# Tidying of the decoder layer program: the Vector engine's schedule of routing steps between expert chunks, plus wrapped and re-indented lines

A Trainium2 kernel in raw Bass, reviewed for correctness before it was run.

## The reference

~~~python
import numpy as np
import jax
import jax.numpy as jnp
def _softmax(x, axis=-1):
    return jax.nn.softmax(x, axis=axis)
def _gelu(x):
    return jax.nn.gelu(x, approximate=True)
def _silu(x):
    return jax.nn.silu(x)
def _sigmoid(x):
    return jax.nn.sigmoid(x)
def _layernorm(x, axis=-1, eps=1e-05):
    m = jnp.mean(x, axis=axis, keepdims=True)
    v = jnp.var(x, axis=axis, keepdims=True)
    return (x - m) / jnp.sqrt(v + eps)
def _scatter_add(tgt, idx, src, axis=0):
    return tgt.at[idx].add(src)
def _segment_sum(src, seg, n):
    return jax.ops.segment_sum(src, seg, n)
kernel_name = 'mk_decoder_postln_d1_seqx_r8_f50fb1'
def setup_inputs(seed: int=0):
    np.random.seed(seed)
    _w = jnp.asarray
    def _rec_inputs():
        import jax
        import jax.numpy as jnp
        _rk = jax.random.key(seed)
        x = 7.22e-05 + 1 * jax.random.normal(jax.random.fold_in(_rk, 1), (32, 64, 256), jnp.float32)
        _lenS = 64 - jax.random.randint(jax.random.fold_in(_rk, 7), (32,), 0, max(1, 64 // 4) + 1, jnp.int32)
        _lenS2 = 64 - jax.random.randint(jax.random.fold_in(_rk, 8), (32,), 0, max(1, 64 // 4) + 1, jnp.int32)
        _ctx_512P = jax.random.normal(jax.random.fold_in(_rk, 11), (32, 16, 64), jnp.float32)
        _ctx_512c = jax.random.dirichlet(jax.random.fold_in(_rk, 511), 0.3 * jnp.ones((16,), jnp.float32), (32, 64))
        _ctx_512t = jnp.einsum('bsk,bkd->bsd', _ctx_512c, _ctx_512P)
        _ctx_512t = _ctx_512t * jax.lax.rsqrt(jnp.mean(jnp.square(_ctx_512t)) + 1e-12) * 0.953939
        ctx_512 = -0.000514642 + 1.00011 * (_ctx_512t + 0.3 * jax.random.normal(jax.random.fold_in(_rk, 611), (32, 64, 64), jnp.float32))
        return (x, ctx_512)
    x, ctx_512 = _rec_inputs()
    def _L0_attn_setup():
        import jax, jax.numpy as jnp
        import numpy as np
        D_MODEL = 256
        N_HEADS = 16
        D_K = D_MODEL // N_HEADS
        EPS = 1e-06
        key = jax.random.key(seed)
        ks = jax.random.split(key, 9)
        s = 1.0 / np.sqrt(D_MODEL)
        return {'x': jax.random.normal(ks[0], (4, 512, D_MODEL), dtype=jnp.float32), 'Wq': jax.random.normal(ks[1], (D_MODEL, D_MODEL), dtype=jnp.float32) * s, 'bq': jnp.zeros((D_MODEL,), dtype=jnp.float32), 'Wk': jax.random.normal(ks[2], (D_MODEL, D_MODEL), dtype=jnp.float32) * s, 'bk': jnp.zeros((D_MODEL,), dtype=jnp.float32), 'Wv': jax.random.normal(ks[3], (D_MODEL, D_MODEL), dtype=jnp.float32) * s, 'bv': jnp.zeros((D_MODEL,), dtype=jnp.float32), 'Wo': jax.random.normal(ks[4], (D_MODEL, D_MODEL), dtype=jnp.float32) * s, 'bo': jnp.zeros((D_MODEL,), dtype=jnp.float32)}
    _L0_attn_all = _L0_attn_setup()
    _L0_attn_in = {k: v for k, v in _L0_attn_all.items() if k in ('Wq', 'bq', 'Wk', 'bk', 'Wv', 'bv', 'Wo', 'bo')}
    del _L0_attn_all
    def _L0_xattn_setup():
        import jax, jax.numpy as jnp
        import numpy as np
        import math
        D_MODEL = 256
        N_HEADS = 16
        N_GROUPS = 4
        HEADS_PER_GROUP = N_HEADS // N_GROUPS
        HEAD_DIM = D_MODEL // N_HEADS
        B, S = (2, 256)
        key = jax.random.key(seed)
        k1, k2, k3, k4, k5 = jax.random.split(key, 5)
        q = jax.random.normal(k1, (B, S, D_MODEL), dtype=jnp.float32)
        k = jax.random.normal(k2, (B, S, N_GROUPS * HEAD_DIM), dtype=jnp.float32)
        v = jax.random.normal(k3, (B, S, N_GROUPS * HEAD_DIM), dtype=jnp.float32)
        lim = 1.0 / math.sqrt(D_MODEL)
        Wc = jax.random.uniform(k4, (D_MODEL, D_MODEL), minval=-lim, maxval=lim, dtype=jnp.float32)
        bc = jax.random.uniform(k5, (D_MODEL,), minval=-lim, maxval=lim, dtype=jnp.float32)
        return {'q': q, 'k': k, 'v': v, 'Wc': Wc, 'bc': bc}
    _L0_xattn_all = _L0_xattn_setup()
    _L0_xattn_in = {k: v for k, v in _L0_xattn_all.items() if k in ('Wc', 'bc')}
    del _L0_xattn_all
    def _L0_ffn_setup():
        import jax, jax.numpy as jnp
        import numpy as np
        B, S, H = (2, 256, 256)
        E, K = (16, 4)
        I_MOE, I_SH = (176, 704)
        key = jax.random.key(seed)
        ks = jax.random.split(key, 9)
        def w(k, shape, fan_in):
            return jax.random.normal(k, shape, jnp.float32) * fan_in ** (-0.5)
        return {'hidden_states': jax.random.normal(ks[0], (B, S, H), jnp.float32), 'router_w': w(ks[1], (E, H), H), 'w_gate': w(ks[2], (E, H, I_MOE), H), 'w_up': w(ks[3], (E, H, I_MOE), H), 'w_down': w(ks[4], (E, I_MOE, H), I_MOE), 'sh_gate': w(ks[5], (H, I_SH), H), 'sh_up': w(ks[6], (H, I_SH), H), 'sh_down': w(ks[7], (I_SH, H), I_SH), 'sh_gate_w': w(ks[8], (H, 1), H)}
    _L0_ffn_all = _L0_ffn_setup()
    _L0_ffn_in = {k: v for k, v in _L0_ffn_all.items() if k in ('router_w', 'w_gate', 'w_up', 'w_down', 'sh_gate', 'sh_up', 'sh_down', 'sh_gate_w')}
    del _L0_ffn_all
    return {'x': x, 'ctx_512': ctx_512, 'L0_attn_Wq': _L0_attn_in['Wq'], 'L0_attn_bq': _L0_attn_in['bq'], 'L0_attn_Wk': _L0_attn_in['Wk'], 'L0_attn_bk': _L0_attn_in['bk'], 'L0_attn_Wv': _L0_attn_in['Wv'], 'L0_attn_bv': _L0_attn_in['bv'], 'L0_attn_Wo': _L0_attn_in['Wo'], 'L0_attn_bo': _L0_attn_in['bo'], 'L0_xattn_Wc': _L0_xattn_in['Wc'], 'L0_xattn_bc': _L0_xattn_in['bc'], 'L0_ffn_router_w': _L0_ffn_in['router_w'], 'L0_ffn_w_gate': _L0_ffn_in['w_gate'], 'L0_ffn_w_up': _L0_ffn_in['w_up'], 'L0_ffn_w_down': _L0_ffn_in['w_down'], 'L0_ffn_sh_gate': _L0_ffn_in['sh_gate'], 'L0_ffn_sh_up': _L0_ffn_in['sh_up'], 'L0_ffn_sh_down': _L0_ffn_in['sh_down'], 'L0_ffn_sh_gate_w': _L0_ffn_in['sh_gate_w']}
def reference(x, ctx_512, L0_attn_Wq, L0_attn_bq, L0_attn_Wk, L0_attn_bk, L0_attn_Wv, L0_attn_bv, L0_attn_Wo, L0_attn_bo, L0_xattn_Wc, L0_xattn_bc, L0_ffn_router_w, L0_ffn_w_gate, L0_ffn_w_up, L0_ffn_w_down, L0_ffn_sh_gate, L0_ffn_sh_up, L0_ffn_sh_down, L0_ffn_sh_gate_w):
    import jax
    import jax.numpy as jnp
    def _L0_attn_ref(x, Wq, bq, Wk, bk, Wv, bv, Wo, bo):
        import jax, jax.numpy as jnp
        import numpy as np
        D_MODEL = 256
        N_HEADS = 16
        D_K = D_MODEL // N_HEADS
        EPS = 1e-06
        b, n, _ = x.shape
        h, d = (N_HEADS, D_K)
        def proj(W, bias):
            y = jnp.einsum('bnm,dm->bnd', x, W) + bias
            return y.reshape(b, n, h, d).transpose(0, 2, 1, 3)
        Q = jax.nn.relu(proj(Wq, bq))
        K = jax.nn.relu(proj(Wk, bk))
        V = proj(Wv, bv)
        pos = jnp.arange(n, dtype=x.dtype)
        decay = jnp.exp(-pos / n)[None, None, :, None]
        Q = Q * decay
        K = K * decay
        KV = jnp.einsum('bhnd,bhne->bhde', K, V)
        Ksum = K.sum(axis=2)
        Z = 1.0 / (jnp.einsum('bhnd,bhd->bhn', Q, Ksum)[..., None] + EPS)
        out = jnp.einsum('bhnd,bhde->bhne', Q, KV) * Z
        out = out.transpose(0, 2, 1, 3).reshape(b, n, h * d)
        return jnp.einsum('bnm,dm->bnd', out, Wo) + bo
    def _L0_xattn_ref(q, k, v, Wc, bc):
        import jax, jax.numpy as jnp
        import numpy as np
        import math
        D_MODEL = 256
        N_HEADS = 16
        N_GROUPS = 4
        HEADS_PER_GROUP = N_HEADS // N_GROUPS
        HEAD_DIM = D_MODEL // N_HEADS
        B, S = (2, 256)
        b, s, _ = q.shape
        qh = q.reshape(b, s, N_GROUPS, HEADS_PER_GROUP, HEAD_DIM).transpose(0, 2, 3, 1, 4)
        kh = k.reshape(b, s, N_GROUPS, HEAD_DIM).transpose(0, 2, 1, 3)
        vh = v.reshape(b, s, N_GROUPS, HEAD_DIM).transpose(0, 2, 1, 3)
        scale = 1.0 / math.sqrt(HEAD_DIM)
        scores = jnp.einsum('bghsd,bgtd->bghst', qh, kh) * scale
        probs = jax.nn.softmax(scores, axis=-1)
        out = jnp.einsum('bghst,bgtd->bghsd', probs, vh)
        out = out.transpose(0, 3, 1, 2, 4).reshape(b, s, D_MODEL)
        return out @ Wc.T + bc
    def _L0_ffn_ref(hidden_states, router_w, w_gate, w_up, w_down, sh_gate, sh_up, sh_down, sh_gate_w):
        import jax, jax.numpy as jnp
        import numpy as np
        B, S, H = (2, 256, 256)
        E, K = (16, 4)
        I_MOE, I_SH = (176, 704)
        orig = hidden_states.shape
        h = hidden_states.reshape(-1, orig[-1])
        N = h.shape[0]
        logits = h @ router_w.T
        probs = jax.nn.softmax(logits.astype(jnp.float32), axis=-1)
        top_vals, top_idx = jax.lax.top_k(probs, K)
        top_vals = top_vals / jnp.maximum(top_vals.sum(-1, keepdims=True), 1e-09)
        top_vals = top_vals.astype(h.dtype)
        comb = jnp.zeros((N, E), h.dtype).at[jnp.arange(N)[:, None], top_idx].add(top_vals)
        g = jnp.einsum('nh,ehi->eni', h, w_gate)
        u = jnp.einsum('nh,ehi->eni', h, w_up)
        y = jnp.einsum('eni,eih->enh', jax.nn.silu(g) * u, w_down)
        routed = jnp.einsum('enh,ne->nh', y, comb)
        shared = jax.nn.silu(h @ sh_gate) * (h @ sh_up) @ sh_down
        sg = jax.nn.sigmoid(h @ sh_gate_w)
        return (routed + sg * shared).reshape(orig)
    x = _layernorm(x + _L0_attn_ref(x, L0_attn_Wq, L0_attn_bq, L0_attn_Wk, L0_attn_bk, L0_attn_Wv, L0_attn_bv, L0_attn_Wo, L0_attn_bo), axis=-1)
    x = _layernorm(x + _L0_xattn_ref(x, ctx_512, ctx_512, L0_xattn_Wc, L0_xattn_bc), axis=-1)
    x = _layernorm(x + _L0_ffn_ref(x, L0_ffn_router_w, L0_ffn_w_gate, L0_ffn_w_up, L0_ffn_w_down, L0_ffn_sh_gate, L0_ffn_sh_up, L0_ffn_sh_down, L0_ffn_sh_gate_w), axis=-1)
    return x
_drawn_inputs = setup_inputs
def setup_inputs(seed=0):
    import zlib
    import numpy as np
    out = dict(_drawn_inputs(seed))
    spreads = {'L0_attn_bq': (0.0, 0.41),
     'L0_attn_bk': (0.0, 0.535),
     'L0_attn_bv': (0.0, 0.1),
     'L0_attn_bo': (0.0, 0.1)}
    factors = {}
    for name, (base, spread) in spreads.items():
        noise = np.random.default_rng([zlib.crc32(name.encode()), seed]).standard_normal(out[name].shape)
        drawn = base * np.exp(spread * noise) if base else spread * noise
        out[name] = jnp.asarray(drawn.astype(out[name].dtype))
    for name, factor in factors.items():
        out[name] = (out[name] * factor).astype(out[name].dtype)
    return out
~~~

## The kernel before

This version passed the check below.

Parts that the change does not touch are left out, as marked.

~~~python
from contextlib import ExitStack
import concourse.bass as bass
from concourse import mybir
F32, F16 = mybir.dt.float32, mybir.dt.float16
U32, I32 = mybir.dt.uint32, mybir.dt.int32
ALU = mybir.AluOpType
ACT = mybir.ActivationFunctionType
AX = mybir.AxisListType.X
P = 128
B, S, D = 32, 64, 256
N = B * S
KC = D // P
HD = 16
NG, HPG = 4, 4
C = NG * HD
AW = P + P // HD
VW = 2 * (HD + 1)
E, TOPK = 16, 4
IM, IS = 176, 704
IC = -(-IS // P)
FULL = (IC - 1) * P
assert IS - FULL == P // 2
W_SCALE = 64.0
W_BACK = 1.0 / W_SCALE
ATTN_EPS, LN_EPS, TOP_MIN = 1e-6, 1e-5, 1e-9
GROUPS = 4
GT = N // GROUPS
TQ = GT // P
GB = GT // S
EPG = E // GROUPS
ROW = D + E + 1
REGION = N + P
DUMP = E * REGION
ROUND = 4
NO_TOKEN = 1 << 20
W_PARTS = dict(q=KC * D, kv=KC * 2 * D, o=KC * D, c=KC * D, r=KC * (E + 1), gu=KC * 2 * IS, dn=IC * D)
# ... lines 37 to 40 left out
W_COLS = _n
W_PIECES = [(0, W_AT["o"]), (W_AT["o"], W_AT["gu"]), (W_AT["gu"], W_AT["dn"]), (W_AT["dn"], W_COLS)]
EG = KC * 2 * IM
EW = EG + KC * D
CF_PARTS = dict(ident=P, head_mask=P, head_pick=P // HD, attn_eps=1, decay_col=1, slot=1, token=TQ, ln_eps=1, iota=E,
# ... lines 46 to 49 left out
    _n += _cols
CF_COLS = _n
R_CHAIN = 31
PER = dict(
    ld_xT=16, ld_x=16, ld_ctx=16, ctx_in=16 * 3 * NG, ld_v=16 * NG, ld_exp=16 * EPG, st_acc=16,
    scattered=16 * TQ * TOPK,
    xT_hi=1, xT_lo=1, ctx_hi=1, ctx_lo=1, v_hi=1, v_lo=1, x_bo=1,
    q_proj=KC, q_relu=KC, kv_proj=TQ, kv_read=2 * TQ, k_relu=TQ,
    kv_state=GB, kv_masked=2 * GB, attn_nd=GB, attn_den=TQ, attn_rec=TQ, attn_div=TQ, attn_T=TQ, attn_hi=TQ, attn_lo=TQ,
    wo_done=TQ, ln1_sum=TQ, ln1_stat=TQ, ln1_mv=TQ, ln1_std=TQ, ln1_rstd=TQ, x1_norm=TQ, x1_bc=TQ,
    x1T=TQ, x1T_hi=TQ, x1T_lo=TQ, x1T_again=TQ, s_done=GB, s_max=GB, m_T=GB, m_copied=GB, st_done=GB,
    exp_done=GB, e_hi=GB, e_lo=GB, pv_done=GB, pv_rec=GB, pv_norm=GB, aT=TQ, aT_hi=TQ, aT_lo=TQ,
    wc_done=TQ, ln2_sum=TQ, ln2_stat=TQ, ln2_mv=TQ, ln2_std=3, ln2_rstd=3, x2_norm=TQ,
    row_hi=TQ, row_lo=TQ, x2T=TQ, x2T_read=TQ, router=1, r_chain=R_CHAIN, r_exp=2, rank=1,
    g_done=IC, u_done=IC - 1, silu=IC, h_mul=IC, h_hi=IC, h_lo=IC, down=TQ, acc_row=TQ,
    w_hi=EPG, w_lo=EPG,
)
SLOT_SEMS = ("xg_in", "xg_T", "xg_read", "meta", "e_gu", "e_silu", "e_mul", "e_hT", "e_hhi", "e_hlo",
             "e_y", "e_yw", "e_id", "e_add")
LAST = N // P // 2
LAST_SEMS = (*(f"f_in{g}" for g in range(LAST)), "f_sum0", "f_sum1", "f_stat", "f_mv", "f_std", "f_rstd", "f_out", "f_st")
ONCE_SEMS = ("ld_const", "ld_w0", "ld_w1", "ld_w2", "ld_w3", "ld_ind", "setup", "ws_hi", "ws_lo", "st_zero", "t_pad", "t_chain", "t_rows",
             "t_packed", "t_tab", "st_pad", "waits_apart")
SETUP = 9
THREE = ((0, 0), (1, 0), (0, 1))
def chunk_rows(c):
    return min(P, IS - c * P)
def decoder_layer_program(nc, t, out):
    xs = nc.dram_tensor("xs_rows", [DUMP + (ROUND - 1) * P, ROW], F32, kind="Internal").ap()
    acc = [nc.dram_tensor(f"acc{p}", [N, D], F32, kind="Internal").ap() for p in range(2)]
    with ExitStack() as ctx:
        def sb(name, shape, dt=F32):
            return ctx.enter_context(nc.sbuf_tensor(name, shape, dt))
        def over(buffer, shape, dt=F32, at=0):
            cols = 1
            for n in shape[1:]:
                cols *= n
            cols = cols if dt != F16 else cols // 2
            view = buffer[0:shape[0], at:at + cols]
            if dt != F32:
                view = view.bitcast(dt)
            names = "abcde"[:len(shape) - 1]
            return view.rearrange(f"p ({' '.join(names)}) -> p {' '.join(names)}", **dict(zip(names, shape[1:])))
        w_stage = sb("w_stage", [P, W_COLS])
# ... lines 94 to 100 left out
        bk_row, bv_row, bo_row, bc_row = (bias_rows[:, n, :] for n in range(4))
        def const(name):
            return cf[:, CF_AT[name]:CF_AT[name] + CF_PARTS[name]]
        ident, head_mask = const("ident"), const("head_mask")
# ... lines 105 to 186 left out
        TAB_ROW, TAB_PAD, TAB_LAPS, TAB_SIX = P, 2 * P, 2 * P + E, 2 * P + E + 1
# ... lines 188 to 204 left out
        bank = [ctx.enter_context(nc.psum_tensor(f"bank{k}", [P, 512], F32)) for k in range(8)]
# ... lines 206 to 210 left out
        sems = {k: ctx.enter_context(nc.semaphore("s_" + k)) for k in (*PER, *ONCE_SEMS, *LAST_SEMS)}
        slot_sem = {k: [ctx.enter_context(nc.semaphore(f"s_{k}{p}")) for p in range(2)]
# ... lines 213 to 215 left out
        def apart(eng, sem, value):
            eng.wait_ge(sem, value)
            eng.sem_inc(sems["waits_apart"], 1)
        def bc(ap, shape):
            return ap.broadcast_to(list(shape))
# ... lines 221 to 224 left out
        def pad_regions(eng, experts):
            for e in experts:
                after = eng.value_load(tab[0:1, TAB_PAD + e:TAB_PAD + e + 1], min_val=0, max_val=DUMP - P)
                eng.dma_start(xs[bass.ds(after, P), :], pad_row[:, :]).then_inc(sems["st_pad"], 16)
        def store_group(eng, i):
            need(eng, "acc_row", i)
# ... lines 231 to 241 left out
        def _(sp):
# ... lines 243 to 274 left out
            def load_experts(i, ns):
                for n in ns:
                    need(sp, "w_hi", i, n)
                    need(sp, "w_lo", i, n)
                    sp.dma_start(e_stage[:, :], t["e_w"][bass.ds(i * EPG + n, 1)].rearrange("a p c -> p (a c)")
                                 ).then_inc(sems["ld_exp"], 16)
            sp.dma_start(cf[:, :], t["cf"]).then_inc(sems["ld_const"], 16)
            sp.dma_start(ch[:, :], t["ch"]).then_inc(sems["ld_const"], 16)
            sp.dma_start(bq_col[:, :], t["bq"]).then_inc(sems["ld_const"], 16)
            sp.dma_start(bias_rows[:, :, :].rearrange("p n d -> p (n d)"), t["biases"].partition_broadcast(P)
                         ).then_inc(sems["ld_const"], 16)
            def load_weights(n):
                a, b = W_PIECES[n]
                sp.dma_start(w_stage[:, a:b], t["w"][:, a:b]).then_inc(sems[f"ld_w{n}"], 16)
            load_xT(0)
            for n in range(len(W_PIECES)):
                load_weights(n)
            sp.wait_ge(sems["setup"], SETUP)
            load_group(0, False)
            sp.dma_start(c16[C:C + NG, 1, :, :], t["pick"]).then_inc(sems["ld_ind"], 16)
            sp.dma_start(acc[1].rearrange("(n p) d -> p n d", p=P),
                         bc(zeros[:, :].unsqueeze(1), [P, N // P, D])).then_inc(sems["st_zero"], 16)
            with sp.Fori(0, GROUPS - 1) as i:
                load_experts(i, [0])
# ... lines 299 to 304 left out
            load_experts(GROUPS - 1, range(1, EPG - 1))
            sp.wait_ge(sems["t_pad"], 1)
            pad_regions(sp, range(0, E, 2))
            for n in range(ROUND - 1):
                sp.dma_start(xs[DUMP + n * P:DUMP + (n + 1) * P, :], pad_row[:, :]).then_inc(sems["st_pad"], 16)
            load_experts(GROUPS - 1, [EPG - 1])
            sp.wait_ge(sems["t_tab"], 1)
            laps = slot_turns(sp)
            sp.wait_ge(sems["st_pad"], 16 * (E + ROUND - 1))
            need(sp, "scattered", GROUPS - 1)
            with sp.Fori(0, 2 * laps + 2) as j:
# ... lines 316 to 339 left out
        def _(pe):
# ... lines 341 to 362 left out
            def kv_state(i, b):
                if b == 0:
                    pe.wait_ge(sems["ws_hi"], len(W_PIECES))
                    pe.wait_ge(sems["ws_lo"], len(W_PIECES))
                q, r = b // 2, (b % 2) * S
                need(pe, "k_relu", i, q + 1)
# ... lines 369 to 444 left out
            def scores_T(i, b):
# ... lines 446 to 449 left out
                if b == 0:
                    pe.wait_ge(sems["ld_ind"], 16)
                    need(pe, "attn_div", i)
                else:
# ... lines 454 to 459 left out
            def values(i, b):
# ... lines 461 to 469 left out
                for hp in range(2):
                    for gp in range(2):
                        a = (hp * 2 + gp) * VW
                        last = three((bN, bP[1])[b % 2][:, a:a + VW],
                                     lambda w, d, k: e16[:, b % 2, d, gp, hp * P:(hp + 1) * P],
                                     lambda w, d, k: v16[:, w, b, gp, :], 1)
                last.then_inc(sems["pv_done"], 1)
            def a_transposes(i, q):
                need(pe, "pv_norm", i, 2 * (q + 1))
# ... lines 479 to 537 left out
            def shared_down(i, q, chunks=range(IC)):
# ... lines 539 to 551 left out
                if chunks[-1] == IC - 1:
                    last.then_inc(sems["down"], 1)
            pe.wait_ge(sems["ld_const"], 64)
            pe.wait_ge(sems["ws_hi"], 1)
            pe.wait_ge(sems["ws_lo"], 1)
            pe.wait_ge(sems["setup"], SETUP)
            def group_pass(i, last):
                q_projection(i)
# ... lines 560 to 605 left out
                if last:
                    pe.wait_ge(sems["t_chain"], T_CHAIN)
                    for n in range(2):
                        turned = pe.transpose(bP[0][0:1, n * P:(n + 1) * P], slot_f[:, n:n + 1], ident)
                    turned.then_inc(sems["t_rows"], 1)
                for q in range(2, TQ):
                    shared_down(i, q)
# ... lines 613 to 633 left out
            def slot_down(j, p, e):
# ... lines 635 to 637 left out
                three((bN, bW)[p][:, 0:D], lambda w, d, k: ehT[:, p, d, k, :],
                      lambda w, d, k: e_w16[:, bass.ds(e, 1), w, EG + k * D:EG + (k + 1) * D].rearrange("p a n -> p (a n)"),
                      KC).then_inc(slot_sem["e_y"][p], 1)
            pe.wait_ge(sems["t_tab"], 1)
            need(pe, "acc_row", GROUPS - 1)
            need(pe, "w_hi", GROUPS - 1)
# ... lines 644 to 672 left out
        def _(act):
            def split_expert(i, n):
                act.wait_ge(sems["ld_exp"], i * PER["ld_exp"] + 16 * (n + 1))
                act.activation(e_w16[:, bass.ds(i * EPG + n, 1), 0, :].rearrange("p a c -> p (a c)"),
                               e_stage[:, :], ACT.Copy, scale=W_SCALE).then_inc(sems["w_hi"], 1)
            act.wait_ge(sems["ld_const"], 64)
            def input_hi(i):
                need(act, "ld_xT", i)
# ... lines 681 to 690 left out
            for n, (a, b) in enumerate(W_PIECES):
                act.wait_ge(sems[f"ld_w{n}"], 16)
                act.activation(w16[:, 0, a:b], w_stage[:, a:b], ACT.Copy, scale=W_SCALE).then_inc(sems["ws_hi"], 1)
            context_hi(0)
            def group_pass(i, last):
# ... lines 696 to 701 left out
                for q in range(TQ):
                    need(act, "kv_read", i, 2 * q + 1)
                    act.activation(kb[:, q, :], kb[:, q, :], ACT.Relu, scale=const("decay_col")
                                   ).then_inc(sems["k_relu"], 1)
                def attention_hi(q):
                    need(act, "attn_T", i, q + 1)
                    need(act, "wo_done", i, max(q - 1, 0))
                    act.activation(a16[:, q % 2, 0, :, :], bP[q % 2][:, 0:D].rearrange("p (c n) -> p c n", c=KC),
                                   ACT.Copy).then_inc(sems["attn_hi"], 1)
                def first_deviation(q):
                    need(act, "ln1_mv", i, q + 1)
                    act.activation(std1[:, q:q + 1], mv1[:, q, 1:2], ACT.Sqrt, bias=const("ln_eps")
                                   ).then_inc(sems["ln1_std"], 1)
                def maxima(b):
                    need(act, "m_T", i, b + 1)
                    act.activation(xh[C:C + NG, 1, b // 2, b % 2, :], half(bP[0])[0:NG, 0:HPG * S], ACT.Copy,
                                   scale=-1.0).then_inc(sems["m_copied"], 1)
                def x1T_hi(q):
                    need(act, "x1T", i, q + 1)
                    if q == 0:
                        need(act, "st_done", i, 0)
                    act.activation(xh[0:C, 0, q, :, :].rearrange("p b (h s) -> p h b s", h=HPG),
                                   bX1[q][0:C, :].rearrange("p (h b s) -> p h b s", h=HPG, b=2), ACT.Copy
                                   ).then_inc(sems["x1T_hi"], 1)
                def deviation(a, b):
                    need(act, "ln2_mv", i, b)
                    act.activation(std2[:, a:b], mv2[:, a:b, 1], ACT.Sqrt, bias=const("ln_eps")).then_inc(sems["ln2_std"], 1)
                def row_hi(q):
                    need(act, "x2_norm", i, q + 1)
                    if q == 0:
                        need(act, "scattered", i, 0)
                        need(act, "x2T", i, 0)
                    act.activation(row16[:, q, 0:D], x2[:, q, :], ACT.Copy).then_inc(sems["row_hi"], 1)
                attention_hi(0)
                attention_hi(1)
                first_deviation(0)
                attention_hi(2)
                first_deviation(1)
                x1T_hi(0)
                attention_hi(3)
                first_deviation(2)
                x1T_hi(1)
                maxima(0)
                first_deviation(3)
                x1T_hi(2)
                for step in range(2, GB + 6):
                    if step == 3:
                        x1T_hi(3)
                    if step <= GB:
                        maxima(step - 1)
                    if 2 <= step < GB + 2:
# ... lines 753 to 756 left out
                        act.activation(e32[:, b % 2, :, :], bE[:, :].rearrange("p (g n) -> p g n", g=2), ACT.Exp,
                                       scale=HD ** -0.5).then_inc(sems["exp_done"], 1)
                        need(act, "exp_done", i, b + 1)
                        if b >= 2:
                            need(act, "pv_done", i, b - 1)
                        act.activation(e16[:, b % 2, 0, :, :], e32[:, b % 2, :, :], ACT.Copy).then_inc(sems["e_hi"], 1)
                    if step >= 6 and step % 2 == 0:
                        q = (step - 6) // 2
# ... lines 765 to 782 left out
                for c in range(IC + 1):
# ... lines 784 to 807 left out
                    if 3 <= c and last:
                        if c == 3:
                            act.wait_ge(sems["t_pad"], 1)
                        pad_regions(act, range(4 * (c - 3) + 1, 4 * (c - 2), 2))
                split_expert(i, 2)
# ... lines 813 to 827 left out
            def slot_weighted(j, p, e, place):
# ... lines 829 to 831 left out
                act.activation(ye[:, p, :], (bN, bW)[p][:, 0:D], ACT.Copy,
                               scale=meta[:, p, bass.ds(place * (E + 1) + e, 1)]
                               ).then_inc(slot_sem["e_yw"][p], 1)
            act.wait_ge(sems["t_tab"], 1)
            laps = slot_turns(act)
            slot_silu(0, 0)
# ... lines 838 to 867 left out
        def _(dve):
            dve.memset(vb[:, :, :, P:P + 1], 1.0).then_inc(sems["setup"], 1)
            dve.memset(mask16[:, TQ, :], 0.0).then_inc(sems["setup"], 1)
            dve.wait_ge(sems["ld_const"], 64)
            dve.tensor_copy(token[:, :], const("token")).then_inc(sems["setup"], 1)
            dve.tensor_copy(count[:, :], const("region")).then_inc(sems["setup"], 1)
            dve.wait_ge(sems["setup"], SETUP)
            def input_lo(i):
                need(dve, "xT_hi", i)
                dve.tensor_tensor(xT16[:, 1, :, :], xT[:, :, :], xT16[:, 0, :, :], ALU.subtract).then_inc(sems["xT_lo"], 1)
            input_lo(0)
            for n, (a, b) in enumerate(W_PIECES):
                dve.wait_ge(sems["ws_hi"], n + 1)
                dve.scalar_tensor_tensor(w16[:, 1, a:b], w_stage[:, a:b], W_SCALE, w16[:, 0, a:b], ALU.mult,
                                         ALU.subtract).then_inc(sems["ws_lo"], 1)
            def split_expert(i, n):
                need(dve, "w_hi", i, n + 1)
                w = e_w16[:, bass.ds(i * EPG + n, 1), :, :].rearrange("p a s c -> p (a s) c")
                dve.scalar_tensor_tensor(w[:, 1, :], e_stage[:, :], W_SCALE, w[:, 0, :], ALU.mult,
                                         ALU.subtract).then_inc(sems["w_lo"], 1)
            def norm_stats(i, q, ln, total, stat, mv):
                need(dve, f"{ln}_sum", i, q + 1)
# ... lines 890 to 893 left out
            def tlink(instruction):
                tdone[0] += 1
                instruction.then_inc(sems["t_chain"], 1)
                dve.wait_ge(sems["t_chain"], tdone[0])
            def expert_tiles():
                tlink(dve.tensor_tensor(passed[:, :], count[:, :], const("region"), ALU.subtract))
                tlink(dve.tensor_tensor(more[:, :, :], bc(passed[:, :].unsqueeze(2), [P, E, E]),
# ... lines 901 to 904 left out
                tlink(dve.tensor_reduce(cum[:, :], tiles_to[:, :, :], AX, ALU.add))
            def slot_experts():
                tlink(dve.tensor_scalar(passed[:, :], cum[:, :], const("slot"), None, ALU.is_le))
                tlink(dve.tensor_tensor(passed_t[:, :], passed[:, :], tiles[:, :], ALU.mult))
# ... lines 909 to 920 left out
            def slot_table():
                dve.wait_ge(sems["t_rows"], 1)
                dve.tensor_copy(tab[0:1, 0:2 * P], bP[0][0:1, 0:2 * P]).then_inc(sems["t_packed"], 1)
                dve.wait_ge(sems["t_packed"], 1)
                experts = tab[0:1, 0:P].rearrange("a (j p) -> a j p", p=2)
                pairs = packed[0:1, 0:P // 2].rearrange("a (t p) -> a t p", p=2)
                fours = packed[0:1, P // 2:P // 2 + P // ROUND].unsqueeze(2)
                dve.scalar_tensor_tensor(packed[0:1, 0:P // 2].unsqueeze(2), experts[:, :, 1:2], float(E),
                                         experts[:, :, 0:1], ALU.mult, ALU.add).then_inc(sems["t_packed"], 1)
                dve.wait_ge(sems["t_packed"], 2)
                dve.scalar_tensor_tensor(fours, pairs[:, :, 1:2], float(E ** 2), pairs[:, :, 0:1], ALU.mult, ALU.add
                                         ).then_inc(sems["t_packed"], 1)
                dve.wait_ge(sems["t_packed"], 3)
                turns = P // ROUND - 1
                dve.scalar_tensor_tensor(tab[0:1, TAB_SIX:TAB_SIX + turns].unsqueeze(2), pairs[:, 1:turns + 1, 0:1],
                                         float(E ** 4), fours[:, 0:turns], ALU.mult, ALU.add).then_inc(sems["t_tab"], 1)
            def group_pass(i, last):
                for q in range(TQ):
                    need(dve, "kv_proj", i, q + 1)
                    if q == 0:
                        need(dve, "kv_state", i, 0)
                    keys, vals = bP[q % 2][:, 0:D], bP[q % 2][:, D:2 * D]
                    dve.scalar_tensor_tensor(kb[:, q, :], keys, W_BACK, bk_row, ALU.mult, ALU.add
                                             ).then_inc(sems["kv_read"], 1)
                    dve.scalar_tensor_tensor(vb[:, q, :, 0:P], vals.rearrange("p (c n) -> p c n", c=KC), W_BACK,
                                             bv_row.rearrange("p (c n) -> p c n", c=KC), ALU.mult, ALU.add
                                             ).then_inc(sems["kv_read"], 1)
                def state_masks(b):
                    need(dve, "kv_state", i, b + 1)
                    if b >= 3:
                        need(dve, "attn_nd", i, b - 2)
                    st = bS[b % 3][:, 0:KC * (P + 1)].rearrange("p (c n) -> p c n", c=KC)
                    blocks = bc(head_mask.unsqueeze(1), [P, KC, P])
                    dve.tensor_tensor(kv_m[:, b % 3, :, 0:P], st[:, :, 0:P], blocks, ALU.mult).then_inc(sems["kv_masked"], 1)
                    dve.tensor_tensor(kv_m[:, b % 3, :, P:AW], bc(st[:, :, P:P + 1], [P, KC, AW - P]),
                                      bc(const("head_pick").unsqueeze(1), [P, KC, AW - P]), ALU.mult
                                      ).then_inc(sems["kv_masked"], 1)
                def attention_rows(q):
                    both = (bN, bE)[q % 2][:, 0:KC * AW].rearrange("p (c n) -> p c n", c=KC)
                    need(dve, "attn_nd", i, 2 * (q + 1))
                    dve.tensor_scalar(den[:, q % 2, :, :], both[:, :, P:AW], const("attn_eps"), None, ALU.add
                                      ).then_inc(sems["attn_den"], 1)
                    need(dve, "attn_den", i, q + 1)
                    dve.reciprocal(den[:, q % 2, :, :], den[:, q % 2, :, :]).then_inc(sems["attn_rec"], 1)
                    need(dve, "attn_rec", i, q + 1)
                    if q >= 2:
                        need(dve, "attn_T", i, q - 1)
                    for c in range(KC):
                        last = dve.tensor_tensor(a32[:, q % 2, c * P:(c + 1) * P].rearrange("p (h d) -> p h d", d=HD),
                                                 both[:, c, 0:P].rearrange("p (h d) -> p h d", d=HD),
                                                 bc(den[:, q % 2, c, :].unsqueeze(2), [P, P // HD, HD]), ALU.mult)
                    last.then_inc(sems["attn_div"], 1)
                def attention_lo(q):
                    need(dve, "attn_hi", i, q + 1)
                    if q >= 2:
                        need(dve, "wo_done", i, q - 1)
                    dve.tensor_tensor(a16[:, q % 2, 1, :, :], bP[q % 2][:, 0:D].rearrange("p (c n) -> p c n", c=KC),
                                      a16[:, q % 2, 0, :, :], ALU.subtract).then_inc(sems["attn_lo"], 1)
                def first_norm(q):
                    need(dve, "wo_done", i, q + 1)
# ... lines 981 to 987 left out
                def first_normed(q):
# ... lines 989 to 991 left out
                    dve.tensor_scalar(x1[:, q, :], x1[:, q, :], mv1[:, q, 0:1], rstd1[:, q:q + 1], ALU.subtract,
                                      ALU.mult).then_inc(sems["x1_norm"], 1)
                def x1T_lo(q):
                    need(dve, "x1T_hi", i, q + 1)
# ... lines 996 to 1019 left out
                def second_normed(a, b):
                    n = {0: 1, 2: 2, 3: 3}[a]
                    need(dve, "ln2_std", i, n)
                    dve.reciprocal(rstd2[:, a:b], std2[:, a:b]).then_inc(sems["ln2_rstd"], 1)
                    need(dve, "ln2_rstd", i, n)
                    for q in range(a, b):
                        dve.tensor_scalar(x2[:, q, :], x2[:, q, :], mv2[:, q, 0:1], rstd2[:, q:q + 1], ALU.subtract,
                                          ALU.mult).then_inc(sems["x2_norm"], 1)
                for step in range(GB + 1):
                    if step == 0:
# ... lines 1030 to 1105 left out
                def top_experts():
# ... lines 1107 to 1121 left out
                    assert done[0] == R_MASK
                def row_weights():
                    link(dve.tensor_reduce(w_sum[:, :], top_v[:, :, 0:TOPK], AX, ALU.add), alone=True)
                    link(dve.tensor_tensor(chosen[:, :, :], mask16[:, 0:TQ, :], prob[:, :, :], ALU.mult))
# ... lines 1126 to 1129 left out
                    link(dve.scalar_tensor_tensor(row[:, :, D:D + E], chosen[:, :, :], W_BACK,
                                                  bc(w_rec[:, :].unsqueeze(2), [P, TQ, E]), ALU.mult, ALU.mult))
                    link(dve.tensor_scalar(token[:, :], token[:, :], float(GT), None, ALU.add), alone=True)
                def region_rows():
                    need(dve, "rank", i)
                    link(dve.tensor_tensor(pos[:, :, :], bE[:, 0:TQ * E].rearrange("p (q e) -> p q e", e=E),
                                           bc(count[:, :].unsqueeze(1), [P, TQ, E]), ALU.add))
                    link(dve.tensor_tensor(count[:, :], count[:, :], bE[:, TQ * E:(TQ + 1) * E], ALU.add), alone=True)
                    link(dve.tensor_tensor(pos_sel[:, :, :, :], onehot[:, :, :, :],
                                           bc(pos[:, :, :].unsqueeze(2), [P, TQ, TOPK, E]), ALU.mult))
                    link(dve.tensor_reduce(pos_f[:, :], pos_sel[:, :, :, :].rearrange("p q j e -> p (q j) e"),
                                           AX, ALU.add))
                    link(dve.tensor_copy(pos_u[:, :], pos_f[:, :]))
                    assert done[0] == R_ROWS
                def shared_gates():
                    need(dve, "r_exp", i)
                    link(dve.tensor_scalar(sg_d[:, :], sg_e[:, :], 1.0, W_SCALE, ALU.add, ALU.mult))
                    link(dve.reciprocal(sg[:, :], sg_d[:, :]))
                def padding_places():
                    need(dve, "r_chain", i, R_ROWS)
                    dve.tensor_copy(tab[0:1, TAB_PAD:TAB_PAD + E], count[0:1, :]).then_inc(sems["t_pad"], 1)
                split_expert(i, 0)
                softmax_shift()
                top_experts()
                between = {0: [row_weights], 1: [region_rows], 4: [shared_gates]}
                if last:
                    between = {0: [row_weights], 1: [region_rows, padding_places], 3: [expert_tiles],
                               4: [shared_gates], 5: [slot_experts]}
                for c in range(IC + 1):
                    if c < IC:
                        n = chunk_rows(c)
                        if c < IC - 1:
                            up = (bK[1], bN)[c % 2][:, :]
                            need(dve, "u_done", i, c + 1)
                        else:
                            up = (bK[0], bP[1])[c % 2][n:2 * n, :]
                            need(dve, "g_done", i, c + 1)
                        to = slice(0, n) if c < IC - 1 else slice(n, 2 * n)
                        need(dve, "silu", i, c + 1)
                        if c >= 2:
                            need(dve, "h_hi", i, c - 1)
                            need(dve, "h_lo", i, c - 1)
                        dve.scalar_tensor_tensor(h32[0:n, c % 2, :], up, W_BACK, gate[to, c % 2, :], ALU.mult,
                                                 ALU.mult).then_inc(sems["h_mul"], 1)
                    if c >= 1:
                        n = chunk_rows(c - 1)
                        need(dve, "h_hi", i, c)
                        if c == 1:
                            need(dve, "down", i, 0)
                        dve.tensor_tensor(h16[0:n, 1, c - 1, :], h32[0:n, (c - 1) % 2, :], h16[0:n, 0, c - 1, :],
                                          ALU.subtract).then_inc(sems["h_lo"], 1)
                    for step in between.get(c, []):
                        step()
                    if c == 2:
                        split_expert(i, 1)
                if last:
                    slot_rows()
                assert done[0] == R_CHAIN, done[0]
                for q in range(TQ):
                    need(dve, "down", i, q + 1)
                    dve.scalar_tensor_tensor(x2[:, q, :], (bW, bT)[q % 2][:, 0:D], sg[:, q:q + 1], x2[:, q, :],
                                             ALU.mult, ALU.add).then_inc(sems["acc_row"], 1)
                    if q == 0:
                        split_expert(i, 2)
                    if q == 1 and not last:
                        input_lo(i + 1)
                    if q == 1 and last:
                        slot_table()
                split_expert(i, 3)
            with dve.Fori(0, GROUPS - 1) as i:
                group_pass(i, False)
            group_pass(GROUPS - 1, True)
            dve.memset(eh[:, :, :], 0.0)
            def slot_read(j, p):
                dve.wait_ge(slot_sem["xg_T"][p], j + 1)
                dve.wait_ge(slot_sem["e_gu"][p], j)
                dve.tensor_copy(xgT[:, p, :, :], half((bT, bE)[p])[:, 0:2 * KC * P].rearrange("p (a n) -> p a n", n=P)
# ... lines 1207 to 1218 left out
            def slot_h_lo(j, p):
                dve.wait_ge(slot_sem["e_hhi"][p], j + 1)
                dve.tensor_tensor(ehT[:, p, 1, :, :], bK[p][:, 0:KC * P].rearrange("p (k n) -> p k n", k=KC),
                                  ehT[:, p, 0, :, :], ALU.subtract).then_inc(slot_sem["e_hlo"][p], 1)
            dve.wait_ge(sems["t_tab"], 1)
            laps = slot_turns(dve)
            slot_read(0, 0)
# ... lines 1226 to 1245 left out
            for g in range(LAST + 2):
# ... lines 1247 to 1252 left out
                if g >= 2:
# ... lines 1254 to 1256 left out
                    dve.scalar_tensor_tensor(fshift[:, g - 2, :], fmv[:, g - 2, :, 0], -1.0, frstd[:, g - 2, :],
                                             ALU.mult, ALU.mult).then_inc(sems["f_rstd"], 1)
                if 1 <= g <= LAST:
                    dve.wait_ge(sems["f_stat"], 2 * g)
# ... lines 1261 to 1263 left out
        def _(pool):
            pool.memset(c16[:, 0, :, :], 0.0)
            pool.memset(c16[0:C, 1, :, :], 0.0).then_inc(sems["setup"], 1)
            pool.memset(v_stage[:, :, :, :], 0.0).then_inc(sems["setup"], 1)
            pool.memset(zeros[:, :], 0.0).then_inc(sems["setup"], 1)
            pool.memset(pad_row[:, 0:ROW - 1], 0.0)
            pool.memset(pad_row[:, ROW - 1:ROW].bitcast(U32), NO_TOKEN).then_inc(sems["setup"], 1)
            for g in range(2):
                pool.wait_ge(sems["setup"], SETUP - 1)
                w = g * (HD + 1) + HD
                ones = pool.memset(v_stage[g * S:(g + 1) * S, :, :, w:w + 1], 1.0)
            ones.then_inc(sems["setup"], 1)
            def prepare(i):
                need(pool, "ld_x", i)
                pool.tensor_tensor(x_in[:, :, :], x_in[:, :, :], bc(bo_row.unsqueeze(1), [P, TQ, D]), ALU.add
                                   ).then_inc(sems["x_bo"], 1)
                need(pool, "ctx_hi", i)
                need(pool, "ctx_in", i, 0)
                pool.tensor_tensor(c_parts[:, 1, :, :], c_stage[:, :, :], c_parts[:, 0, :, :], ALU.subtract
                                   ).then_inc(sems["ctx_lo"], 1)
                need(pool, "v_hi", i)
                need(pool, "pv_done", i, 0)
                pool.tensor_tensor(v16[:, 1, :, :, :].rearrange("p b g n -> p (b g n)"),
                                   v_stage[:, :, :, :].rearrange("p b g n -> p (b g n)"),
                                   v16[:, 0, :, :, :].rearrange("p b g n -> p (b g n)"), ALU.subtract
                                   ).then_inc(sems["v_lo"], 1)
            prepare(0)
            def group_pass(i, last):
                for q in range(TQ):
                    need(pool, "x1_norm", i, q + 1)
                    need(pool, "ln1_sum", i, q + 1)
                    pool.tensor_tensor(x_in[:, q, :], x1[:, q, :], bc_row, ALU.add).then_inc(sems["x1_bc"], 1)
                for b in range(GB):
                        need(pool, "e_hi", i, b + 1)
                        need(pool, "exp_done", i, b + 1)
                        if b >= 2:
                            need(pool, "pv_done", i, b - 1)
                        pool.tensor_tensor(e16[:, b % 2, 1, :, :], e32[:, b % 2, :, :], e16[:, b % 2, 0, :, :],
                                           ALU.subtract).then_inc(sems["e_lo"], 1)
                for q in range(TQ):
                    need(pool, "row_hi", i, q + 1)
                    pool.tensor_tensor(row16[:, q, D:2 * D], x2[:, q, :], row16[:, q, 0:D], ALU.subtract
                                       ).then_inc(sems["row_lo"], 1)
                if not last:
                    prepare(i + 1)
                need(pool, "r_chain", i, R_ROWS)
                apart(pool, sems["row_lo"], (i + 1) * PER["row_lo"])
                for q in range(TQ):
                    for k in range(TOPK):
                        a = q * TOPK + k
                        pool.indirect_dma_start(xs, bass.IndirectOffsetOnAxis(ap=pos_u[:, a:a + 1], axis=0),
                                                row[:, q, :], None).then_inc(sems["scattered"], 16)
            with pool.Fori(0, GROUPS - 1) as i:
                group_pass(i, False)
            group_pass(GROUPS - 1, True)
            need(pool, "st_acc", GROUPS - 1)
            pool.wait_ge(sems["st_zero"], 16)
            pool.wait_ge(sems["t_tab"], 1)
            laps = slot_turns(pool)
            with pool.Fori(0, 2 * laps + 2) as j:
# ... lines 1324 to 1335 left out
R_SHIFT, R_MASK, R_ROWS = 3, 17, 29
T_CHAIN = 16
# ... lines 1338 to 1355 left out
def kernel(**inputs):
# ... lines 1357 to 1395 left out
    args = {k: nc.dram_tensor(f"in_{k}", v.shape, mybir.dt.from_np(v.dtype), kind="ExternalInput").ap()
            for k, v in data.items()}
    out = nc.dram_tensor("out_0", (N, D), F32, kind="ExternalOutput").ap()
# ... lines 1399 to 1403 left out
~~~

## The change

The revision makes the program easier to read while keeping the instruction streams it emits. On the Vector engine, the dictionary that named which routing step follows which chunk of the shared expert becomes explicit conditions on `c` and `last` inside the chunk loop. The rest wraps long lines (the list of one-time semaphores, the second norm's deviation, the masked attention state) and brings the Pool engine's loop over `e_lo` back to normal indentation.

~~~diff
--- before.py
+++ after.py
@@ -67,10 +67,10 @@
 SLOT_SEMS = ("xg_in", "xg_T", "xg_read", "meta", "e_gu", "e_silu", "e_mul", "e_hT", "e_hhi", "e_hlo",
              "e_y", "e_yw", "e_id", "e_add")
 LAST = N // P // 2
 LAST_SEMS = (*(f"f_in{g}" for g in range(LAST)), "f_sum0", "f_sum1", "f_stat", "f_mv", "f_std", "f_rstd", "f_out", "f_st")
-ONCE_SEMS = ("ld_const", "ld_w0", "ld_w1", "ld_w2", "ld_w3", "ld_ind", "setup", "ws_hi", "ws_lo", "st_zero", "t_pad", "t_chain", "t_rows",
-             "t_packed", "t_tab", "st_pad", "waits_apart")
+ONCE_SEMS = ("ld_const", "ld_w0", "ld_w1", "ld_w2", "ld_w3", "ld_ind", "setup", "ws_hi", "ws_lo", "st_zero", "t_pad",
+             "t_chain", "t_rows", "t_packed", "t_tab", "st_pad", "waits_apart")
 SETUP = 9
 THREE = ((0, 0), (1, 0), (0, 1))
 def chunk_rows(c):
     return min(P, IS - c * P)
@@ -724,9 +724,10 @@
                                    bX1[q][0:C, :].rearrange("p (h b s) -> p h b s", h=HPG, b=2), ACT.Copy
                                    ).then_inc(sems["x1T_hi"], 1)
                 def deviation(a, b):
                     need(act, "ln2_mv", i, b)
-                    act.activation(std2[:, a:b], mv2[:, a:b, 1], ACT.Sqrt, bias=const("ln_eps")).then_inc(sems["ln2_std"], 1)
+                    act.activation(std2[:, a:b], mv2[:, a:b, 1], ACT.Sqrt, bias=const("ln_eps")
+                                   ).then_inc(sems["ln2_std"], 1)
                 def row_hi(q):
                     need(act, "x2_norm", i, q + 1)
                     if q == 0:
                         need(act, "scattered", i, 0)
@@ -950,9 +951,10 @@
                     if b >= 3:
                         need(dve, "attn_nd", i, b - 2)
                     st = bS[b % 3][:, 0:KC * (P + 1)].rearrange("p (c n) -> p c n", c=KC)
                     blocks = bc(head_mask.unsqueeze(1), [P, KC, P])
-                    dve.tensor_tensor(kv_m[:, b % 3, :, 0:P], st[:, :, 0:P], blocks, ALU.mult).then_inc(sems["kv_masked"], 1)
+                    dve.tensor_tensor(kv_m[:, b % 3, :, 0:P], st[:, :, 0:P], blocks, ALU.mult
+                                      ).then_inc(sems["kv_masked"], 1)
                     dve.tensor_tensor(kv_m[:, b % 3, :, P:AW], bc(st[:, :, P:P + 1], [P, KC, AW - P]),
                                       bc(const("head_pick").unsqueeze(1), [P, KC, AW - P]), ALU.mult
                                       ).then_inc(sems["kv_masked"], 1)
                 def attention_rows(q):
@@ -1150,12 +1152,8 @@
                     dve.tensor_copy(tab[0:1, TAB_PAD:TAB_PAD + E], count[0:1, :]).then_inc(sems["t_pad"], 1)
                 split_expert(i, 0)
                 softmax_shift()
                 top_experts()
-                between = {0: [row_weights], 1: [region_rows], 4: [shared_gates]}
-                if last:
-                    between = {0: [row_weights], 1: [region_rows, padding_places], 3: [expert_tiles],
-                               4: [shared_gates], 5: [slot_experts]}
                 for c in range(IC + 1):
                     if c < IC:
                         n = chunk_rows(c)
                         if c < IC - 1:
@@ -1177,12 +1175,22 @@
                         if c == 1:
                             need(dve, "down", i, 0)
                         dve.tensor_tensor(h16[0:n, 1, c - 1, :], h32[0:n, (c - 1) % 2, :], h16[0:n, 0, c - 1, :],
                                           ALU.subtract).then_inc(sems["h_lo"], 1)
-                    for step in between.get(c, []):
-                        step()
+                    if c == 0:
+                        row_weights()
+                    if c == 1:
+                        region_rows()
+                        if last:
+                            padding_places()
                     if c == 2:
                         split_expert(i, 1)
+                    if c == 3 and last:
+                        expert_tiles()
+                    if c == 4:
+                        shared_gates()
+                    if c == 5 and last:
+                        slot_experts()
                 if last:
                     slot_rows()
                 assert done[0] == R_CHAIN, done[0]
                 for q in range(TQ):
@@ -1293,14 +1301,14 @@
                     need(pool, "x1_norm", i, q + 1)
                     need(pool, "ln1_sum", i, q + 1)
                     pool.tensor_tensor(x_in[:, q, :], x1[:, q, :], bc_row, ALU.add).then_inc(sems["x1_bc"], 1)
                 for b in range(GB):
-                        need(pool, "e_hi", i, b + 1)
-                        need(pool, "exp_done", i, b + 1)
-                        if b >= 2:
-                            need(pool, "pv_done", i, b - 1)
-                        pool.tensor_tensor(e16[:, b % 2, 1, :, :], e32[:, b % 2, :, :], e16[:, b % 2, 0, :, :],
-                                           ALU.subtract).then_inc(sems["e_lo"], 1)
+                    need(pool, "e_hi", i, b + 1)
+                    need(pool, "exp_done", i, b + 1)
+                    if b >= 2:
+                        need(pool, "pv_done", i, b - 1)
+                    pool.tensor_tensor(e16[:, b % 2, 1, :, :], e32[:, b % 2, :, :], e16[:, b % 2, 0, :, :],
+                                       ALU.subtract).then_inc(sems["e_lo"], 1)
                 for q in range(TQ):
                     need(pool, "row_hi", i, q + 1)
                     pool.tensor_tensor(row16[:, q, D:2 * D], x2[:, q, :], row16[:, q, 0:D], ALU.subtract
                                        ).then_inc(sems["row_lo"], 1)
~~~

## The check

The check is the build for the chip, then a run in the instruction-level simulator with its race detector on. The run must end, and the outputs must be finite and agree with the reference within bounds. The ways it can end:

A. it passes
B. a data race: two accesses to the same memory (SBUF, PSUM or DRAM) that nothing orders, a PSUM bank conflict among them
C. a semaphore race: a wait that different increments can meet, or an increment or clear that is not ordered with a wait and can change what the wait sees
D. deadlock or hang: instructions wait on each other for ever, whether the build finds the cycle, the simulator stops, or the run times out
E. NaN or inf turns up in an output or on the way
F. wrong values: finite, but they differ from the reference by more than the check allows
G. a read of memory that was never written or still holds another tile's data, or an access out of bounds
H. the build refuses the kernel: no space, an operand or instruction that the hardware rules do not allow, or a check of the builder such as low-precision accumulation
I. the chip stops the program with an error

## The review, before the run

The version before passed, so the question is whether any engine's instruction stream, semaphore set or buffer use differs now. Each hunk is taken in order of risk.

**The DVE chunk loop.** `IC` is 6 (704 over 128, rounded up), so `for c in range(IC + 1)` runs c = 0..6. The old code ran `between.get(c, [])` after the `h_lo` block and then `if c == 2: split_expert(i, 1)`. The traces compare as follows.

- Passes with `last` false, old: 0 `row_weights`, 1 `region_rows`, 2 `split_expert(i, 1)`, 4 `shared_gates`. New: the same, because `padding_places`, `expert_tiles` and `slot_experts` are all guarded by `last`.
- Last pass, old: 0 `row_weights`; 1 `region_rows` then `padding_places`; 2 `split_expert(i, 1)`; 3 `expert_tiles`; 4 `shared_gates`; 5 `slot_experts`. New: the same, in the same order inside each trip.
- c = 6 has no step in either version. The old dictionary had no entry at 2, so moving `split_expert` among the conditions swaps nothing.

**Position within a trip.** The new conditions stand after the `if c >= 1:` block and at the indentation of `if c < IC:`. At c = 0 `row_weights()` follows `h_mul`, as before. They are not nested in the `h_lo` branch, which would have dropped c = 0.

**Chains that depend on this order.** `link` counts `r_chain`, and the asserts `done[0] == R_ROWS` (29) at the end of `region_rows` and `done[0] == R_CHAIN` (31) after the loop still hold, since `shared_gates` adds its two links at c = 4. `padding_places` waits for `R_ROWS`, which `region_rows` has just issued on the same engine. Pool's scatter waits on the same value. `tlink` numbers run `expert_tiles`, `slot_experts`, `slot_rows`, as before, so PE's `pe.wait_ge(sems["t_chain"], T_CHAIN)` sees the same 16.

The Trainium skill's VectorE page says that program order alone does not protect a dependent read on that engine. The waits inside `link` and `tlink` that cover this are unedited.

**Python scoping.** This is the place that deserves the least trust. `last` is now tested inside the loop rather than before it. The visible loop body assigns only `n`, `up` and `to`. The `last = dve.tensor_tensor(...)` in `attention_rows` is local to that nested function. The later `if last: slot_rows()` already relied on `last` surviving the loop. `c` is not rebound by the called closures.

The old inner `for step in ...` rebound `step` to a function; the new code leaves it at its earlier integer. No visible code reads `step` afterwards, and arithmetic on the function would have failed before. Nothing visible after the loop reads `between`.

**Control flow.** `last` is a Python bool from `group_pass(i, False)` and `group_pass(GROUPS - 1, True)`. The conditions are resolved at build time both inside and outside the `Fori`.

**`ONCE_SEMS`.** The 17 names are the same in the same order, only wrapped between `"t_pad"` and `"t_chain"`. No comma is missing, so no two strings fuse and no semaphore is lost.

**`deviation` and `state_masks`.** Each moves only the closing parenthesis and `.then_inc` to the next line. Operands, bias, semaphore and increment are unchanged: `kv_masked` still gets two increments per b and `ln2_std` three per group.

**Pool `e_lo` loop.** All the waits and the subtract remain inside `for b in range(GB)`: 8 trips and 8 increments, matching `e_lo=GB`. The following `for q in range(TQ)` stays outside it. The `pv_done` wait still guards reuse of `e16[:, b % 2]`.

**Buffers, banks, shapes, dtypes, numerics.** No operand, access pattern or wait value is edited, so PSUM reuse (`bE` read by `region_rows`, `bK`, `bN` and `bP` by the chunk loop) keeps its order. No new read of unwritten memory and no new instruction form appears.

Chances: A 97%, B 0.6%, C 0.4%, D 0.5%, E 0.2%, F 0.4%, G 0.3%, H 0.5%, I 0.1%.

Forecast: A

## The result

The version passed the check.

## Which parts matter

Each of these was run through the same check:

- the change without its part at lines 728 to 728 (from `act.activation(std2[:, a:b], mv2[:, a:b, 1], ACT.Sqrt, bias=const("ln_`) of the kernel before: passed the check
- the change without its part at lines 954 to 954 (from `dve.tensor_tensor(kv_m[:, b % 3, :, 0:P], st[:, :, 0:P], blocks, ALU.m`) of the kernel before: passed the check
- the change without its part at lines 1297 to 1302 (from `need(pool, "e_hi", i, b + 1)`) of the kernel before: passed the check

## Why

The change holds because every part of it should hand the engines the same instructions, waits and increments as before. The one part that rewrites logic is the DVE chunk loop, and it can be checked by counting.

**Order of the routing steps.** `IC` is 6, so `for c in range(IC + 1)` gives c = 0 to 6. In the last pass the old loop and the new one both give: `row_weights` at 0, `region_rows` then `padding_places` at 1, `split_expert(i, 1)` at 2, `expert_tiles` at 3, `shared_gates` at 4, `slot_experts` at 5, nothing at 6. In the other passes the three steps under `last` fall away in both forms. The old dictionary had no entry at 2, so the place of `split_expert` among the conditions changes nothing.

**The count that guards this order.** `top_experts` ends at `R_MASK` = 17 and `region_rows` ends at `assert done[0] == R_ROWS`, which is 29. `region_rows` has five links, so `row_weights` must bring seven. The two links of `shared_gates` then give `R_CHAIN` = 31.

Had `region_rows` been put before `row_weights`, the first assert would have met 22. Had `shared_gates` been lost, the second would have met 29. Both slips would stop at build time (not run).

**Steps that these asserts do not guard.** `padding_places`, `expert_tiles` and `slot_experts` do not count in `done`.
- `expert_tiles` writes `cum` in its last link, and the first instruction of `slot_experts` reads `cum`. Trip 3 before trip 5 keeps that order, and `tlink` waits after each instruction. Exchanged trips would have read `cum` before it was written (not run).
- Without its `if last:`, `padding_places` would raise `t_pad` in the first pass. `sp.wait_ge(sems["t_pad"], 1)` could then be met by that pass's increment and would no longer stand for the last pass's copy of `count`. That order would rest on other waits, such as SP's wait for `w_lo` in `load_experts` (not run).

**Indentation.** The new conditions stand level with `if c >= 1:`. One level deeper, trip 0 would have skipped `row_weights`, and the assert in `region_rows` would have met 22 (not run).

**Pool's `e_lo` loop.** All four statements stay inside `for b in range(GB)`, which gives eight increments of `e_lo` against `e_lo=GB` in `PER`. One level too far left, the subtract would have run once per pass, giving one increment of `e_lo` where `PER` counts eight (not run). The run that kept the old indentation here passed, as the whole change did.

**Wrapped lines.** In `deviation` and `state_masks` the `.then_inc` still hangs on the same instruction. The two runs that each left out one of these wraps passed. In `ONCE_SEMS` the comma after `"t_pad"` survives the line break. Without it Python would join two names, and `sems["t_pad"]` would not exist (not run).

**What is not settled.** No run left out the DVE loop part or the `ONCE_SEMS` part alone. Both were present in all four passing runs, three with a part left out and one whole, so they are shown to pass but were not compared on their own. The runs report a pass and not an instruction listing, so the identity of the streams rests on reading. The bodies in the left-out lines, such as parts of `row_weights` and `slot_experts`, are taken as unchanged because the diff does not touch them.

## On a chip

By the code, the change emits the same instructions and waits, so it should open no question for a chip that the kernel before did not already carry. Whether that kernel runs rightly on a chip is not shown by any run here.

## The review in hindsight

The forecast was right. The deciding step was the trip-by-trip comparison of the old dictionary with the new conditions for both values of `last`, including the remark that "The old dictionary had no entry at 2". That closed the place where the logic was rewritten, and the check on `ONCE_SEMS` closed the wrap where a lost comma would have fused two names.

The review also looked at what Python names the rewrite touches: `last`, `c`, `step` and `between`. That is the right worry for code that builds a program through nested functions.

There is one small gap. It leaned on the two asserts for the chain, but did not say that `padding_places`, `expert_tiles` and `slot_experts` lie outside `done`. For those three the asserts do not check the order; the reading of the trips does, and the review had in fact done that reading.

## What to carry to other kernels

When a table of steps inside a build-time loop becomes explicit conditions, write out old and new order for each trip and for each value of the flag, and check the indentation at the first trip. See which steps a counter assert covers and which only the written order protects. For wrapped or re-indented lines, check that list commas survive, that each increment stays on its instruction, and that the loop body still holds every statement.
